# A change to a kernel

A Trainium2 kernel in raw Bass for eight cores. Each change is traced through the code before it is run; then its result is given, and at the end why.

## The inputs

From the reference program:

~~~python
kernel_name = 'mk_prb_d1_jaxref_r8_a3f553'
~~~

The reference program's inputs, by name, type and shape, before any split over the cores:

~~~text
L0_attn_hidden_states: float32 [2, 2048, 128]
L0_attn_Wqkv: float32 [128, 384]
L0_attn_bqkv: float32 [384]
L0_attn_Wout: float32 [128, 128]
L0_attn_bout: float32 [128]
L0_ffn_Wqkv: float32 [6, 128, 3072]
L0_ffn_q_scale: float32 [6, 64]
L0_ffn_k_scale: float32 [6, 64]
L0_ffn_Wo: float32 [6, 1024, 128]
L0_ffn_ln_g: float32 [6, 128]
L0_ffn_ln_b: float32 [6, 128]
L0_ffn_W1: float32 [6, 128, 682]
L0_ffn_b1: float32 [6, 682]
L0_ffn_W2: float32 [6, 341, 128]
L0_ffn_b2: float32 [6, 128]
~~~

## The kernel

This version passes the check below. Parts that the changes do not touch are left out, as marked.

~~~python
import math
from collections import namedtuple
from contextlib import ExitStack
import numpy as np
import concourse.bass as bass
from concourse import mybir
P = 128
BATCH, SEQ, D = 2, 2048, 128
DEPTH, HEADS, DH = 6, 16, 64
INNER = HEADS * DH
WIN = 32
WINS = P // WIN
HALF = DH // 2
# ... lines 14 to 17 left out
NH, NDH, NM = 16, 8, 64
NL = SEQ // NM
PINV_ITERS = 6
PAIRS = NH // 2
EPS = 1e-5
# ... lines 23 to 28 left out
LOCAL = HALO_TILES + SLAB_TILES
# ... lines 30 to 33 left out
LN_TILES = BT + LOCAL
CHUNK = 4 * P
CHUNKS = SEQ // CHUNK
UH = HEADS // 2
UW = UH * DH
UP = UH // 2
R_SCALE = 256.0
# ... lines 41 to 44 left out
C_IDENT = C_ROT + 4 * LOCAL * DH
# ... lines 46 to 64 left out
    half = np.arange(0, DH, 2, dtype=np.float32)
# ... lines 66 to 74 left out
    for k, tab in enumerate([cos * sc * QK_SCALE, sin * sc * QK_SCALE, cos / sc, sin / sc]):
# ... lines 76 to 91 left out
def after(eng, sem, n):
    if n >= 0:
        eng.wait_ge(sem, n + 1)
# ... lines 95 to 104 left out
def program(nc, hid, slab, a_wqkv, a_bqkv, a_wout, a_bout, wqkv, q_scale, k_scale, wo, ln_g, ln_b, w1, b1, w2, b2,
# ... lines 106 to 110 left out
    with ctx:
        def sb(name, shape, dt=fp32, scope=ctx):
            return scope.enter_context(nc.sbuf_tensor(name, shape, dt))
        def sem(name):
            return ctx.enter_context(nc.semaphore(name))
        psum = ctx.enter_context(nc.psum_tensor("psum", [P, 8 * 512], fp32))
        bank = [psum[:, i * 512:(i + 1) * 512] for i in range(8)]
# ... lines 118 to 121 left out
        ident = consts[:, C_IDENT:C_IDENT + P]
# ... lines 123 to 131 left out
        def rows(h):
            return slice(64 * h, 64 * h + 64)
# ... lines 134 to 137 left out
        wo_sb = sb("wo_sb", [P, HEADS // 2, D])
        tab = sb("tab", [P, 2, 4, LOCAL, DH])
        w_in = [sem("w_in0"), sem("w_in1")]
        wo_in, w1_in, w2_in = sem("wo_in"), sem("w1_in"), sem("w2_in")
        w_high, w_low, f_tab = (sem(n) for n in ("w_high", "w_low", "f_tab"))
# ... lines 143 to 149 stand in the diff
            sp.dma_start(w2_sb[:, 0:2, :], w2[layer, 0:2 * P, :].rearrange("(c p) n -> p c n", p=P)).then_inc(w2_in, 16)
            sp.dma_start(w2_sb[0:FROWS[2], 2, :], w2[layer, 2 * P:FF, :]).then_inc(w2_in, 16)
        def make_table(layer, k):
            for hf in range(2):
                dst, src = slice(hf * HALF, (hf + 1) * HALF), (hf + k) % 2
# ... lines 155 to 162 left out
        with ExitStack() as ny:
# ... lines 164 to 177 left out
            zb = sb("zb", [P, PAIRS, 2 * NDH], scope=ny)
# ... lines 179 to 183 left out
            with ExitStack() as scope:
                xtok = sb("xtok", [P, LN_TILES, D], scope=scope)
                stats = sb("stats0", [P, LN_TILES, 6], scope=scope)
                small = sb("small0", [P, 6, LN_TILES], scope=scope)
                xn = sb("xn0", [P, 2, 4, D], scope=scope)
# ... lines 189 to 191 left out
                STATS = 7
                x_first, x_zero, s_newton = sem("x_first"), sem("x_zero"), sem("s_newton")
                with nc.Block() as block:
# ... lines 195 to 242 left out
                    def _(dve):
                        mean, var, diff, r, sq = (small[:, k, :] for k in (0, 1, 2, 4, 5))
                        def moments(n):
                            first, end = BATCHES[n]
                            b, done = slice(first, end), STATS * n + end
# ... lines 248 to 357 left out
                    def _(pe):
# ... lines 359 to 375 left out
                        for n, (first, count) in enumerate(GROUPS):
# ... lines 377 to 383 left out
                            if n == len(GROUPS) - 1:
# ... lines 385 to 387 left out
                                for k in range(2):
                                    nc.tensor.matmul(bank[2 + 2 * k][:, 0:NM], aw[:, k * D:(k + 1) * D], xl[:, :], start=True, stop=True)\
                                        .then_inc(a_lp, 1)
                            step(lambda k: plain_unit(n - 1 - k) if 0 <= n - 1 - k < CHUNKS else None)
                        pe.wait_ge(s_put, len(GROUPS))
# ... lines 393 to 402 stand in the diff
                p3T = sb("p3T", [P, 2, CHUNK], scope=inner)
                nmx, nm2 = sb("nmx", [P, 2], scope=inner), sb("nm2", [P, 2, 2], scope=inner)
                sum3, sum1, rsum3 = (sb("sum3", [P, 2, 2], scope=inner), sb("sum1", [P, 2], scope=inner),
# ... lines 406 to 409 left out
                b_s, b_half, b_max, b_e, b_sum, b_rs, b_z, b_tr, b_u, b_zT, b_ztr, b_pick = (
                    sem(n) for n in ("b_s", "b_half", "b_max", "b_e", "b_sum", "b_rs", "b_z", "b_tr", "b_u", "b_zT", "b_ztr", "b_pick"))
                b_pT_act, b_pT_dve = sem("b_pT_act"), sem("b_pT_dve")
# ... lines 413 to 421 stand in the diff
                        s2 = bank[7][:, 0:PAIRS * NM].rearrange("p (n m) -> p n m", m=NM)
                        nc.vector.tensor_reduce(pick[:, :, :], ident.rearrange("p (g a c) -> p a c g", g=4, a=2), AX.X, ALU.add)\
# ... lines 424 to 426 left out
                        def landmarks_max():
                            dve.wait_ge(c_x, 1)
                            dve.wait_ge(c_s, 1)
                            nc.vector.tensor_reduce(m2[:, :], s2, AX.X, ALU.max).then_inc(c_x, 1)
                            dve.wait_ge(c_x, 2)
                            nc.vector.tensor_tensor(e2[:, :, :], s2, m2[:, :].unsqueeze(2).broadcast_to([P, PAIRS, NM]),
                                                    ALU.subtract).then_inc(c_x, 1)
                        def landmarks_norm():
                            dve.wait_ge(c_x, 4)
                            nc.vector.tensor_reduce(d2[:, :], e2[:, :, :], AX.X, ALU.add).then_inc(c_x, 1)
# ... lines 437 to 447 stand in the diff
                                after(dve, b_max, u.g - 2)
                                for h in range(2):
                                    after(dve, b_s, 2 * u.g + h)
                                    nc.vector.tensor_reduce(nm2[:, u.slot, h:h + 1], s3[h], AX.X, ALU.max, negate=True).then_inc(b_half, 1)
# ... lines 452 to 508 left out
                    def _(pe):
# ... lines 510 to 540 left out
                        def step(at):
# ... lines 542 to 566 left out
                            if u:
# ... lines 568 to 572 left out
                                products(u, 2)
# ... lines 574 to 597 stand in the diff
                            v = viT if it else x2T
                            for g in range(GR):
                                after(pe, i_v, n + g)
                                product(bank[2 * g], v, x2, g).then_inc(i_kv, 1)
                                product(bank[2 * g + 1], x2, v, g).then_inc(i_kvt, 1)
                            for g in range(GR):
                                after(pe, i_kvT, n + g)
                                after(pe, i_t1, n + g)
                                product(bank[2 * g], kvT, ti, g).then_inc(i_a, 1)
                            for g in range(GR):
                                after(pe, i_t2, n + g)
                                product(bank[2 * g], kvT, ti, g).then_inc(i_b, 1)
                            for g in range(GR):
                                after(pe, i_t3, n + g)
# ... lines 612 to 619 stand in the diff
                        for i in range(2, PIECES):
# ... lines 621 to 623 left out
                    def _(pool):
                        nc.gpsimd.memset(yp[:, :, :], 0.0).then_inc(y_zero, 1)
                        for i in range(PIECES):
# ... lines 627 to 630 left out
                            nc.gpsimd.tensor_tensor(wqkv_lo[:, 0, c], stage[:, i % 2, :], wqkv_hi[:, 0, c], ALU.subtract).then_inc(w_low, 1)
# ... lines 632 to 635 left out
                    def _(dve):
                        for it in range(PINV_ITERS):
                            n = GR * it
                            for k, (ready, done) in enumerate(((i_kv, i_t1), (i_a, i_t2), (i_b, i_t3))):
                                for g in range(GR):
# ... lines 641 to 647 stand in the diff
                        nc.vector.tensor_copy(yp[:, :, 0:2 * NDH], bank[0][:, 0:PAIRS * 2 * NDH].rearrange("p (n c) -> p n c", c=2 * NDH))
                    @block.scalar
# ... lines 650 to 656 stand in the diff
                                after(act, i_kvt, n + g)
                                nc.scalar.copy(kvT[:, g, :, :], lane(2 * g + 1)).then_inc(i_kvT, 1)
                            for g in range(GR):
                                after(act, i_vn, n + g)
                                nc.scalar.mul(viT[:, g, :, :], lane(2 * g + 1), 0.25).then_inc(i_v, 1)
        with ExitStack() as scope:
            def buf(name, shape, dt=fp32):
                return sb(name, shape, dt, scope)
            xs_hi, xs_lo = buf("xs_hi", [P, 2, P], part), buf("xs_lo", [P, 2, P], part)
# ... lines 666 to 685 stand in the diff
            hb = buf("hb", [P, FK, P])
            TABLE_AT = {1: (0,), 8: (1,), 9: (2, 3)}
            OWN_START = N_UNITS
            p1 = buf("p1", [P, 2, NH, NM])
            p1T = buf("p1T", [P, PAIRS, P])
            oTa = buf("oTa", [P, P])
# ... lines 692 to 704 stand in the diff
            den_done, rden_ready, p_ready = sem("den_done"), sem("rden_ready"), sem("p_ready")
            pT_mm, pT_ready, av_mm, oT_ready = (sem(n) for n in ("pT_mm", "pT_ready", "av_mm", "oT_ready"))
# ... lines 707 to 714 stand in the diff
            bA, bT, bS, bX, bO, bY, bF = bank[0:2], bank[2], bank[3], bank[4], bank[5], bank[6], bank[7]
            s1 = psum[:, 0:NH * NM].rearrange("p (h m) -> p h m", m=NM)
# ... lines 717 to 724 left out
            with nc.Block() as block:
                @block.sync
                def _(sp):
                    def step(at, own):
# ... lines 729 to 744 left out
                        if u and u.half == 1:
# ... lines 746 to 751 left out
                            for x in range(2):
                                tok, by_win = vtok[:, u.slot, x, :, :, :], v2[x * 64:x * 64 + 2 * WIN, u.slot, :, :, :, :]
                                sp.dma_start(by_win[WIN:2 * WIN, 0, :, :, :], tok[0:WIN, :, :, :]).then_inc(v2_ready[u.slot], 16)
                                for w in range(1, WINS):
                                    sp.dma_start(by_win[:, w, :, :, :], tok[(w - 1) * WIN:(w + 1) * WIN, :, :, :])\
                                        .then_inc(v2_ready[u.slot], 16)
                    pipeline(step)
                @block.gpsimd
                def _(pool):
                    nc.gpsimd.memset(vtok[:, 1, :, :, :, :], 0.0)
                    nc.gpsimd.memset(kb[:, :, :, P:P + WIN], 0.0).then_inc(init, 1)
                    def step(at, own):
                        t = own(1)
                        if t is not None:
                            after(pool, d_rd, t)
                            nc.gpsimd.tensor_tensor(p1[:, t % 2, :, :], p1[:, t % 2, :, :],
# ... lines 768 to 780 stand in the diff
                                s = u.g - 2 * FIRST[layer - 1]
                                c = slice((s - 2) * PIECE, (s - 1) * PIECE)
                                if 2 <= s <= PIECES + 1:
                                    pool.wait_ge(w_high, PIECES * layer + s - 1)
                                    nc.gpsimd.tensor_tensor(wqkv_lo[:, layer % 2, c], stage[:, s % 2, :], wqkv_hi[:, layer % 2, c],
                                                            ALU.subtract).then_inc(w_low, 1)
                                for k in TABLE_AT.get(s, ()):
                                    after(pool, k_used, final_unit(layer - 2))
# ... lines 789 to 800 stand in the diff
                            after(pool, v_mm, 2 * (u.n - 2) + 1)
                            nc.gpsimd.tensor_tensor(xs_lo[:, u.slot, :], xa[:, u.t * P:(u.t + 1) * P], xs_hi[:, u.slot, :],
                                                    ALU.subtract).then_inc(xs_low, 1)
                        u = at(2)
                        if u:
                            after(pool, rden_ready, u.g)
                            nc.gpsimd.tensor_tensor(e[:, u.half, :, :], e[:, u.half, :, :],
                                                    rden[:, u.half, :].unsqueeze(2).broadcast_to([P, UH, 2 * WIN]),
                                                    ALU.mult).then_inc(p_ready, 1)
                    pipeline(step)
                @block.scalar
                def _(act):
                    def step(at, own):
# ... lines 814 to 844 left out
                        if u:
                            after(act, sub_done, u.g)
# ... lines 847 to 859 stand in the diff
                            after(act, f2_val, u.n - 1)
                            nc.scalar.activation(xnT[:, :], bF[:, P:2 * P], ACT.Identity,
                                                 scale=par[:, u.layer, B_G:B_G + 1], bias=par[:, u.layer, B_B:B_B + 1]).then_inc(f2_xT, 1)
                        u = at(3)
# ... lines 864 to 872 stand in the diff
                            after(act, y_mm, u.n - 2)
                            nc.scalar.copy(oT[:, u.slot, u.half, :, :], bO[:, :].rearrange("p (c q) -> p c q", c=4)).then_inc(oT_ready, 1)
# ... lines 875 to 879 left out
                        if t is not None:
                            after(act, d_tr, t)
                            after(act, d_o, t - 1)
                            nc.scalar.copy(p1T[:, :, :], psum[:, 2 * 512:4 * 512].rearrange("p (n c) -> p n c", n=PAIRS)).then_inc(d_pT, 1)
# ... lines 884 to 920 left out
                        if u:
                            for layer in range(1, DEPTH):
                                s = u.g - 2 * FIRST[layer - 1]
                                c = slice((s - 1) * PIECE, s * PIECE)
                                if 1 <= s <= PIECES:
                                    act.wait_ge(w_in[(s - 1) % 2], 16 * (PIECES // 2 * layer + (s - 1) // 2 + 1))
                                    after(act, v_mm, final_unit(layer - 2))
                                    nc.scalar.copy(wqkv_hi[:, layer % 2, c], stage[:, (s - 1) % 2, :]).then_inc(w_high, 1)
                    pipeline(step)
                @block.vector
                def _(dve):
                    s_view = bS[:, :].rearrange("p (h c) -> p h c", c=2 * WIN)
                    def add_to_stream(source, t, done, scalar, op0):
                        for h in range(2):
                            dst = xa[rows(h), t * P + h:(t + 1) * P + h]
# ... lines 936 to 943 stand in the diff
                        if u and u.half == 1:
# ... lines 945 to 947 left out
                            else:
                                for h in range(2):
                                    dst = xa[rows(h), u.t * P + h:(u.t + 1) * P + h]
# ... lines 951 to 969 left out
                        if u:
                            after(dve, max_done, u.g)
                            after(dve, pT_mm, u.g - 2)
                            nc.vector.tensor_tensor(e[:, u.half, :, :], s_view, sm[:, u.half, :].unsqueeze(2).broadcast_to([P, UH, 2 * WIN]),
                                                    ALU.subtract).then_inc(sub_done, 1)
                        t = own(2)
                        if t is not None:
                            after(dve, d_y, t)
                            nc.vector.tensor_tensor(att[:, t, :], bS[:, 0:D], att[:, t, :], ALU.add).then_inc(d_add, 1)
                        t = own(0)
                        if t is not None:
# ... lines 981 to 983 left out
                            after(dve, d_max, t)
# ... lines 985 to 1005 stand in the diff
                        if v and v.half == 1:
                            after(dve, f2_y, v.n)
                            y2 = bY[:, P:2 * P]
                            if v.n < HALO_TILES:
                                add_to_stream(y2, v.t, f2_halo, earlier, ALU.mult)
                                dve.wait_ge(f2_halo, 2)
                                for h in range(2):
                                    dst = xa[rows(h), v.t * P + h:(v.t + 1) * P + h]
                                    last = nc.vector.tensor_scalar(dst, dst, par_halo[rows(h), :], None, ALU.add)
# ... lines 1015 to 1030 stand in the diff
                            after(dve, k_sq, u.g)
# ... lines 1032 to 1045 stand in the diff
                        t = own(0)
                        if t is not None:
                            after(dve, d_e, t)
                            after(dve, d_rd, t - 1)
                            nc.vector.tensor_reduce(d1[:, :], p1[:, t % 2, :, :], AX.X, ALU.add).then_inc(d_sum, 1)
# ... lines 1051 to 1087 stand in the diff
                def _(pe):
                    def project(u, out_bank, first, done):
# ... lines 1090 to 1092 left out
                        nc.tensor.matmul(out_bank, xs_lo[:, u.slot, :], wqkv_hi[:, lb, c], start=False, stop=True).then_inc(done, 1)
                    def up(u, dst, first, done):
# ... lines 1095 to 1099 left out
                        last.then_inc(done, 1)
                    def step(at, own):
                        u = at(2)
                        if u:
                            after(pe, qb_ready, u.g)
                            after(pe, kb_ready, u.g)
                            after(pe, sub_done, u.g - 1)
                            nc.tensor.matmul(bS[:, :], identb[:, :], mask[:, 0 if u.t == HALO_TILES else 1, :], start=True, stop=True)
# ... lines 1108 to 1116 stand in the diff
                            after(pe, v_raw, N_UNITS - 1)
                            after(pe, k_used, N_UNITS - 1)
# ... lines 1119 to 1124 left out
                        if t is not None:
                            after(pe, d_oT, t)
                            nc.tensor.matmul(bS[:, 0:D], oTa[:, :], awout[:, :], start=True, stop=True).then_inc(d_y, 1)
# ... lines 1128 to 1157 left out
                        if u:
# ... lines 1159 to 1162 left out
                            last.then_inc(qT_mm, 1)
                        u = at(8)
                        if u and u.half == 1:
# ... lines 1166 to 1171 left out
                                                        start=(k == 0), stop=(k == FK - 1))
# ... lines 1173 to 1192 stand in the diff
                            after(pe, kb_ready, N_UNITS - 1)
# ... lines 1194 to 1206 left out
                        if u:
                            after(pe, kn_ready, u.g)
                            after(pe, qb_ready, u.g)
                            for c in range(UP):
                                last = nc.tensor.transpose(bT[:, c * P:(c + 1) * P], qkn[:, 1, 2 * c:2 * c + 2, :].rearrange("p a d -> p (a d)"), ident)
# ... lines 1212 to 1218 stand in the diff
                                after(pe, f2_res, u.n - 2)
                            for c in range(4):
                                last = nc.tensor.matmul(bY[:, 0:P], wo_sb[:, u.half * 4 + c, :], oT[:, u.slot, u.half, c, :],
# ... lines 1222 to 1243 left out
            with nc.Block() as block:
# ... lines 1245 to 1252 left out
                def _(dve):
                    for h in range(2):
                        after(dve, fin_mm, h)
                        dst = att[:, :, 64 * h:64 * h + 64]
# ... lines 1257 to 1279 left out
        before = np.zeros((max(-start, 0), D), x.dtype)
# ... lines 1281 to 1294 left out
~~~

## The check

Each version is built for the chip and then run in the instruction-level simulator with its race detector on. The run must end, and the outputs must be finite and agree with the reference within bounds. A version can fail by a data race, a semaphore race, a deadlock, NaN or inf, wrong values, a read of memory that it has not written, or a refusal by the build. The simulator fills memory that was never written with NaN and refuses most reads of bytes that still belong to an earlier tile. The race detector takes semaphore waits and drains, with what follows from them, as order. Queue order serves between TensorE's matmuls and transposes, except in the row-tile case below; on another engine it does not order a compute instruction's write after an earlier compute instruction's read, whatever the distance. It also counts as data races, when nothing orders them, two engines on one PSUM bank and 32-partition quadrant, reads included; two matmuls from different row tiles of one tiling mode into one bank and quadrant; and two Pool instructions in which different Q7 cores both read or both write the same 16 partitions, the cores being counted from each operand's start partition. A wait on an engine's compute instruction covers its earlier compute instructions. Most reads of SBUF or PSUM bytes last written under another tensor's name are refused, padding included.

## Change 1, to the kernel above

~~~diff
--- before.py
+++ after.py
@@ -143,7 +143,9 @@
         def load_wqkv(sp, layer, i):
             sp.dma_start(stage[:, i % 2, :], wqkv[layer, :, i * PIECE:(i + 1) * PIECE]).then_inc(w_in[i % 2], 16)
         def load_wo(sp, layer):
-            sp.dma_start(wo_sb[:, :, :], wo[layer, :, :, :]).then_inc(wo_in, 16)
+            for x in range(2):
+                for h in range(2):
+                    sp.dma_start(wo_sb[rows(x), h:HEADS // 2:2, :], wo[layer, rows(h), x:HEADS // 2:2, :]).then_inc(wo_in, 16)
         def load_w1(sp, layer):
             sp.dma_start(w1_sb[:, layer % 2, :], w1[layer, :, :]).then_inc(w1_in, 16)
         def load_w2(sp, layer):
@@ -393,10 +395,10 @@
                         for k, c in enumerate(Q_PARTS):
                             nc.tensor.matmul(bank[k][:, 0:c.stop - c.start], aw[:, 0:D], xq[:, c], start=True, stop=True).then_inc(a_q, 1)
             GR, PER = 4, PAIRS // 4
-            x2 = sb("x2", [P, GR, PER, P], scope=ny)
+            x2 = sb("x2", [P, GR, PER, NM], scope=ny)
             e2 = sb("e2", [P, PAIRS, NM], scope=ny)
             m2, d2 = sb("m2", [P, PAIRS], scope=ny), sb("d2", [P, PAIRS], scope=ny)
-            idc = sb("idc", [P, 3, P], scope=ny)
+            idc = sb("idc", [P, 3, NM], scope=ny)
             c_s, c_x = sem("c_s"), sem("c_x")
             with ExitStack() as inner:
                 p3 = sb("p3", [P, 2, SEQ], scope=inner)
@@ -413,9 +415,9 @@
                 with nc.Block() as block:
                     @block.gpsimd
                     def _(pool):
-                        nc.gpsimd.memset(x2[:, :, :, :], 0.0)
                         for k, v in enumerate((7.0, 15.0, 13.0)):
-                            last = nc.gpsimd.tensor_scalar(idc[:, k, :], ident, v, None, ALU.mult)
+                            for h in range(2):
+                                last = nc.gpsimd.tensor_scalar(idc[rows(h), k, :], ident[rows(h), rows(h)], v, None, ALU.mult)
                         last.then_inc(c_x, 1)
                     @block.vector
                     def _(dve):
@@ -437,11 +439,8 @@
                             dve.wait_ge(c_x, 5)
                             nc.vector.reciprocal(m2[:, :], d2[:, :]).then_inc(c_x, 1)
                             dve.wait_ge(c_x, 6)
-                            x2f = x2[:, :, :, :].rearrange("p g j c -> p (g j) c")
-                            for h in range(2):
-                                nc.vector.tensor_tensor(x2f[rows(h), :, 64 * h:64 * h + 64], e2[rows(h), :, :],
-                                                        m2[rows(h), :].unsqueeze(2).broadcast_to([64, PAIRS, NM]),
-                                                        ALU.mult).then_inc(c_x, 1)
+                            nc.vector.tensor_tensor(x2[:, :, :, :].rearrange("p g j c -> p (g j) c"), e2[:, :, :],
+                                                    m2[:, :].unsqueeze(2).broadcast_to([P, PAIRS, NM]), ALU.mult).then_inc(c_x, 1)
                         def step(at):
                             u = at(0)
                             if u:
@@ -574,24 +573,27 @@
                                 products(u, 3)
                         run_steps(step, PAIRS, 2, plain_unit)
             with ExitStack() as inner:
-                x2T, viT, kvT, ti = (sb(n, [P, GR, PER, P], scope=inner) for n in ("x2T", "viT", "kvT", "ti"))
+                x2T, viT, kvT, ti = (sb(n, [P, GR, PER, NM], scope=inner) for n in ("x2T", "viT", "kvT", "ti"))
                 c_xT = sem("c_xT")
                 i_v, i_kv, i_kvt, i_kvT, i_t1, i_a, i_t2, i_b, i_t3, i_vn = (
                     sem(n) for n in ("i_v", "i_kv", "i_kvt", "i_kvT", "i_t1", "i_a", "i_t2", "i_b", "i_t3", "i_vn"))
                 y_mm_a, y_zero = sem("y_mm_a"), sem("y_zero")
                 with nc.Block() as block:
                     def lane(b):
-                        return bank[b][:, 0:PER * P].rearrange("p (j c) -> p j c", j=PER)
+                        return bank[b][:, 0:PER * NM].rearrange("p (j c) -> p j c", j=PER)
                     def product(out_bank, left_T, right, g):
                         for j in range(PER):
-                            last = nc.tensor.matmul(out_bank[:, j * P:(j + 1) * P], left_T[:, g, j, :], right[:, g, j, :],
-                                                    start=True, stop=True)
+                            for h in range(2):
+                                last = nc.tensor.matmul(out_bank[rows(h), j * NM:(j + 1) * NM], left_T[rows(h), g, j, :],
+                                                        right[rows(h), g, j, :], start=True, stop=True)
                         return last
                     @block.tensor
                     def _(pe):
                         for g in range(GR):
                             for j in range(PER):
-                                last = nc.tensor.transpose(bank[2 * g][:, j * P:(j + 1) * P], x2[:, g, j, :], ident)
+                                for h in range(2):
+                                    last = nc.tensor.matmul(bank[2 * g][rows(h), j * NM:(j + 1) * NM], x2[rows(h), g, j, :],
+                                                            ident[rows(h), rows(h)], start=True, stop=True)
                             last.then_inc(c_xT, 1)
                         for it in range(PINV_ITERS):
                             n = GR * it
@@ -612,8 +614,9 @@
                                 product(bank[2 * g + 1], ti, v, g).then_inc(i_vn, 1)
                         after(pe, i_v, GR * PINV_ITERS + GR - 1)
                         for m in range(PAIRS):
-                            last = nc.tensor.matmul(bank[0][:, m * 2 * NDH:(m + 1) * 2 * NDH], viT[:, m // PER, m % PER, :],
-                                                    zb[:, m, :], start=True, stop=True)
+                            for h in range(2):
+                                last = nc.tensor.matmul(bank[0][rows(h), m * 2 * NDH:(m + 1) * 2 * NDH],
+                                                        viT[rows(h), m // PER, m % PER, :], zb[rows(h), m, :], start=True, stop=True)
                         last.then_inc(y_mm_a, 1)
                     @block.sync
                     def _(sp):
@@ -641,7 +644,7 @@
                                     after(dve, ready, n + g)
                                     if k == 0:
                                         after(dve, i_vn, n + g - GR)
-                                    nc.vector.tensor_tensor(ti[:, g, :, :], idc[:, k, :].unsqueeze(1).broadcast_to([P, PER, P]),
+                                    nc.vector.tensor_tensor(ti[:, g, :, :], idc[:, k, :].unsqueeze(1).broadcast_to([P, PER, NM]),
                                                             lane(2 * g), ALU.subtract).then_inc(done, 1)
                         dve.wait_ge(y_mm_a, 1)
                         dve.wait_ge(y_zero, 1)
@@ -650,7 +653,7 @@
                     def _(act):
                         for g in range(GR):
                             after(act, c_xT, g)
-                            nc.scalar.copy(x2T[:, g, :, :], bank[2 * g][:, 0:PER * P].rearrange("p (j c) -> p j c", j=PER)).then_inc(i_v, 1)
+                            nc.scalar.copy(x2T[:, g, :, :], lane(2 * g)).then_inc(i_v, 1)
                         for it in range(PINV_ITERS):
                             n = GR * it
                             for g in range(GR):
@@ -666,20 +669,20 @@
             sq = buf("sq", [P, 2 * UW])
             ss0, ss = buf("ss0", [P, 2 * UH]), buf("ss", [P, 2, 2 * UH])
             lns, r0 = buf("lns", [P, 2 * UH]), buf("r0", [P, 2, 2 * UH])
-            r1, r = buf("r1", [P, 2 * UH]), buf("r", [P, 2, 2 * UH])
-            rc, rs = (buf(n, [P, 2, 2, UH, DH]) for n in ("rc", "rs"))
+            r1, r2, r = buf("r1", [P, 2 * UH]), buf("r2", [P, 2 * UH]), buf("r", [P, 2, 2 * UH])
+            rc, rs = (buf(n, [P, 2, 2, UH, 2, HALF]) for n in ("rc", "rs"))
             qkn = buf("qkn", [P, 2, UH, DH])
-            qb = buf("qb", [P, UP, WINS, 2, WIN])
+            qb = buf("qb", [P, UP, P])
             kb = buf("kb", [P, 2, UP, WIN + P])
             vtok = buf("vtok", [P, 2, 2, 2, 4, DH])
             v2 = buf("v2", [P, 2, WINS, 2, 4, DH])
             sm = buf("sm", [P, 2, UH])
             e = buf("e", [P, 2, UH, 2 * WIN])
             den, rden = buf("den", [P, UH]), buf("rden", [P, 2, UH])
-            pT = buf("pT", [P, 2, 4, 4, 2, WIN])
+            pT = buf("pT", [P, 2, 4, P])
             oT = buf("oT", [P, 2, 2, 4, P])
             stats, mv, ve = buf("stats", [P, 2, 6]), buf("mv", [P, 2, 2]), buf("ve", [P, 2, 1])
-            lv, v0, v1, vr = (buf(n, [P, 2, 1]) for n in ("lv", "v0", "v1", "vr"))
+            lv, v0, v1, v2n, vr = (buf(n, [P, 2, 1]) for n in ("lv", "v0", "v1", "v2n", "vr"))
             xn = buf("xn", [P, P])
             xnT = buf("xnT", [P, P])
             ge = buf("ge", [P, FK, P])
@@ -692,13 +695,13 @@
             m1, d1, rd1 = buf("m1", [P, NH]), buf("d1", [P, NH]), buf("rd1", [P, 2, NH])
             d_s, d_max, d_sub, d_e, d_sum, d_rd, d_n, d_tr, d_pT, d_o, d_oT, d_y, d_add = (sem(n) for n in (
                 "d_s", "d_max", "d_sub", "d_e", "d_sum", "d_rd", "d_n", "d_tr", "d_pT", "d_o", "d_oT", "d_y", "d_add"))
-            init, zeros = sem("init"), sem("zeros")
+            init = sem("init")
             xs_high, xs_low = sem("xs_high"), sem("xs_low")
             q_mm, k_mm, v_mm = sem("q_mm"), sem("k_mm"), sem("v_mm")
             q_sq, k_sq, v_raw = sem("q_sq"), sem("k_sq"), sem("v_raw")
             ss_sum, ss_ready, ln_done, r0_ready = (sem(n) for n in ("ss_sum", "ss_ready", "ln_done", "r0_ready"))
-            nt_sq, nt_half, r_ready = sem("nt_sq"), sem("nt_half"), sem("r_ready")
-            q_used, k_used, rot_ready = sem("q_used"), sem("k_used"), sem("rot_ready")
+            nt_sq, nt_half, nt_sum, r_ready = sem("nt_sq"), sem("nt_half"), sem("nt_sum"), sem("r_ready")
+            q_used, k_used, rot_q, rot_k = sem("q_used"), sem("k_used"), sem("rot_q"), sem("rot_k")
             qn_ready, kn_ready, qT_mm, kT_mm = sem("qn_ready"), sem("kn_ready"), sem("qT_mm"), sem("kT_mm")
             qb_ready, halo_ready, kb_ready = sem("qb_ready"), sem("halo_ready"), sem("kb_ready")
             s_mm, max_done, sub_done, e_ready = (sem(n) for n in ("s_mm", "max_done", "sub_done", "e_ready"))
@@ -707,8 +710,8 @@
             y_mm, y_used = sem("y_mm"), sem("y_used")
             v2_ready = [sem("v2_ready0"), sem("v2_ready1")]
             v2_tail = sem("v2_tail")
-            f1_mm, f1_stat, f1_mv, f1_ve, f1_ln, f1_r0, f1_nt, f1_r = (
-                sem(n) for n in ("f1_mm", "f1_stat", "f1_mv", "f1_ve", "f1_ln", "f1_r0", "f1_nt", "f1_r"))
+            f1_mm, f1_stat, f1_mv, f1_ve, f1_ln, f1_r0, f1_nt, f1_ns, f1_r = (
+                sem(n) for n in ("f1_mm", "f1_stat", "f1_mv", "f1_ve", "f1_ln", "f1_r0", "f1_nt", "f1_ns", "f1_r"))
             f2_norm, f2_tr, f2_xT = (sem(n) for n in ("f2_norm", "f2_tr", "f2_xT"))
             f2_gate, f2_val, f2_gelu, f2_h, f2_y, f2_halo, f2_res = (
                 sem(n) for n in ("f2_gate", "f2_val", "f2_gelu", "f2_h", "f2_y", "f2_halo", "f2_res"))
@@ -768,13 +771,42 @@
                                                     rd1[:, t % 2, :].unsqueeze(2).broadcast_to([P, NH, NM]), ALU.mult).then_inc(d_n, 1)
                         u = at(1)
                         if u:
+                            h = u.half
+                            after(pool, r0_ready, u.g)
+                            after(pool, r_ready, u.g - 1)
+                            nc.gpsimd.tensor_tensor(r1[:, :], r0[:, h, :], r0[:, h, :], ALU.mult).then_inc(nt_sq, 1)
+                            after(pool, nt_sq, u.g)
+                            nc.gpsimd.tensor_tensor(r2[:, :], r1[:, :], ss[:, h, :], ALU.mult).then_inc(nt_half, 1)
+                            after(pool, nt_half, u.g)
+                            nc.gpsimd.tensor_scalar(r1[:, :], r2[:, :], -0.5 * R_SCALE ** 2, 1.5, ALU.mult, ALU.add).then_inc(nt_sum, 1)
+                            after(pool, nt_sum, u.g)
+                            after(pool, kn_ready, u.g - 2)
+                            nc.gpsimd.tensor_tensor(r[:, h, :], r1[:, :], r0[:, h, :], ALU.mult).then_inc(r_ready, 1)
+                        u = at(1)
+                        if u:
                             after(pool, r_ready, u.g)
-                            after(pool, rot_ready, u.g)
+                            after(pool, rot_q, u.g)
+                            after(pool, qT_mm, u.g - 1)
+                            nc.gpsimd.tensor_tensor(qkn[:, 0, :, :], rc[:, u.half, 0, :, :, :].rearrange("p h f d -> p h (f d)"),
+                                                    r[:, u.half, 0:UH].unsqueeze(2).broadcast_to([P, UH, DH]), ALU.mult).then_inc(qn_ready, 1)
+                        u = at(1)
+                        if u:
+                            after(pool, r_ready, u.g)
+                            after(pool, rot_k, u.g)
                             after(pool, kT_mm, u.g - 1)
-                            for k, done in enumerate((qn_ready, kn_ready)):
-                                nc.gpsimd.tensor_tensor(qkn[:, k, :, :], rc[:, u.half, k, :, :],
-                                                        r[:, u.half, k * UH:(k + 1) * UH].unsqueeze(2).broadcast_to([P, UH, DH]),
-                                                        ALU.mult).then_inc(done, 1)
+                            nc.gpsimd.tensor_tensor(qkn[:, 1, :, :], rc[:, u.half, 1, :, :, :].rearrange("p h f d -> p h (f d)"),
+                                                    r[:, u.half, UH:2 * UH].unsqueeze(2).broadcast_to([P, UH, DH]), ALU.mult).then_inc(kn_ready, 1)
+                        u = at(6)
+                        if u and u.half == 1:
+                            i = u.slot
+                            after(pool, f1_r0, u.n)
+                            after(pool, f1_r, u.n - 2)
+                            nc.gpsimd.tensor_scalar(v1[:, i, :], v0[:, i, :], v0[:, i, :], ve[:, i, :], ALU.mult, ALU.mult).then_inc(f1_nt, 1)
+                            after(pool, f1_nt, u.n)
+                            nc.gpsimd.tensor_scalar(v2n[:, i, :], v1[:, i, :], -0.5, 1.5, ALU.mult, ALU.add).then_inc(f1_ns, 1)
+                            after(pool, f1_ns, u.n)
+                            after(pool, f2_norm, u.n - 2)
+                            nc.gpsimd.tensor_scalar(vr[:, i, :], v2n[:, i, :], v0[:, i, :], None, ALU.mult).then_inc(f1_r, 1)
                         u = at(0)
                         if u:
                             for layer in range(1, DEPTH):
@@ -789,12 +821,21 @@
                                     make_table(layer, k)
                         u = at(0)
                         if u:
-                            for k, used in enumerate((q_used, k_used)):
-                                after(pool, used, u.g)
-                                for hf in range(2):
-                                    dst = rc[:, u.half, k, :, hf * HALF:(hf + 1) * HALF]
-                                    last = nc.gpsimd.tensor_tensor(dst, dst, rs[:, u.half, k, :, (1 - hf) * HALF:(2 - hf) * HALF], ALU.add)
-                            last.then_inc(rot_ready, 1)
+                            after(pool, q_used, u.g)
+                            whole = rc[:, u.half, 0, :, :, :].rearrange("p h f d -> p (h f d)")
+                            nc.gpsimd.tensor_tensor(whole, whole, rs[:, u.half, 0, :, :, :].rearrange("p h f d -> p (h f d)"), ALU.add)\
+                                .then_inc(rot_q, 1)
+                        u = at(0)
+                        if u:
+                            after(pool, k_used, u.g)
+                            whole = rc[:, u.half, 1, :, :, :].rearrange("p h f d -> p (h f d)")
+                            nc.gpsimd.tensor_tensor(whole, whole, rs[:, u.half, 1, :, :, :].rearrange("p h f d -> p (h f d)"), ALU.add)\
+                                .then_inc(rot_k, 1)
+                        u = at(0)
+                        if u:
+                            after(pool, ss_sum, u.g)
+                            after(pool, nt_half, u.g - 2)
+                            nc.gpsimd.tensor_scalar(ss[:, u.half, :], ss0[:, :], 1e-24, None, ALU.max).then_inc(ss_ready, 1)
                         u = at(-1)
                         if u and u.half == 0:
                             after(pool, xs_high, u.n)
@@ -847,13 +888,9 @@
                             nc.scalar.activation(e[:, u.half, :, :], e[:, u.half, :, :], ACT.Exp).then_inc(e_ready, 1)
                         u = at(1)
                         if u:
-                            act.wait_ge(zeros, 1)
                             after(act, qT_mm, u.g)
                             after(act, s_mm, u.g - 1)
-                            for hp in range(2):
-                                last = nc.scalar.copy(qb[rows(hp), :, :, hp, :],
-                                                      bT[rows(hp), :].rearrange("p (c w q) -> p c w q", c=UP, w=WINS))
-                            last.then_inc(qb_ready, 1)
+                            nc.scalar.copy(qb[:, :, :], bT[:, :].rearrange("p (c q) -> p c q", c=UP)).then_inc(qb_ready, 1)
                         u = at(7)
                         if u and u.half == 1:
                             after(act, f2_tr, u.n)
@@ -864,9 +901,7 @@
                         if u:
                             after(act, pT_mm, u.g)
                             after(act, av_mm, u.g - 2)
-                            for x in range(2):
-                                last = nc.scalar.copy(pT[rows(x), u.half, :, :, x, :], bX[rows(x), :].rearrange("p (i j q) -> p i j q", i=4, j=4))
-                            last.then_inc(pT_ready, 1)
+                            nc.scalar.copy(pT[:, u.half, :, :], bX[:, :].rearrange("p (i j) -> p i j", i=4)).then_inc(pT_ready, 1)
                         u = at(4)
                         if u:
                             after(act, av_mm, u.g)
@@ -936,8 +971,6 @@
                             last = nc.vector.scalar_tensor_tensor(out=dst, in0=source[rows(h), :], scalar=scalar[rows(h), :], in1=dst,
                                                                   op0=op0, op1=ALU.add)
                         last.then_inc(done, 1)
-                    nc.vector.memset(qb[:, :, :, :, :], 0.0)
-                    nc.vector.memset(pT[:, :, :, :, :, :], 0.0).then_inc(zeros, 1)
                     nc.vector.tensor_tensor(par_halo[:, :], par[:, 0, B_B2:B_B2 + 1], earlier, ALU.mult).then_inc(f2_halo, 1)
                     def step(at, own):
                         u = at(6)
@@ -985,21 +1018,22 @@
                             after(dve, d_tr, t - 2)
                             nc.vector.tensor_tensor(p1[:, t % 2, :, :], s1, m1[:, :].unsqueeze(2).broadcast_to([P, NH, NM]), ALU.subtract)\
                                 .then_inc(d_sub, 1)
-                        u, f = at(0), at(6)
-                        f = f if f and f.half == 1 else None
                         def rotate(u, k, source, ready, done):
-                            by_head = source.rearrange("p (h d) -> p h d", d=DH)
+                            by_head = source.rearrange("p (h f d) -> p h f d", f=2, d=HALF)
                             dve.wait_ge(f_tab, 4 * (u.layer + 1))
                             after(dve, ready, u.g)
                             after(dve, kn_ready, u.g - 2)
-                            for out, i in ((rc, 2 * k), (rs, 2 * k + 1)):
-                                last = nc.vector.tensor_tensor(out[:, u.half, k, :, :], by_head,
-                                                               tab[:, u.layer % 2, i, u.t:u.t + 1, :].broadcast_to([P, UH, DH]), ALU.mult)
+                            for out, i in ((rc[:, u.half, k, :, :, :], 2 * k), (rs[:, u.half, k, :, ::-1, :], 2 * k + 1)):
+                                last = nc.vector.tensor_tensor(out, by_head,
+                                                               tab[:, u.layer % 2, i, u.t:u.t + 1, :].rearrange("p t (f d) -> p t f d", f=2)
+                                                               .broadcast_to([P, UH, 2, HALF]), ALU.mult)
                             last.then_inc(done, 1)
-                        if f:
-                            after(dve, f1_mm, f.n)
-                            after(dve, f1_mv, f.n - 2)
-                            nc.vector.bn_stats(stats[:, f.slot, :], bF[:, 0:P]).then_inc(f1_stat, 1)
+                        u = at(6)
+                        if u and u.half == 1:
+                            after(dve, f1_mm, u.n)
+                            after(dve, f1_mv, u.n - 2)
+                            nc.vector.bn_stats(stats[:, u.slot, :], bF[:, 0:P]).then_inc(f1_stat, 1)
+                        u = at(0)
                         if u:
                             rotate(u, 0, bA[0][:, :], q_sq, q_used)
                         v = at(8)
@@ -1015,16 +1049,19 @@
                                 last.then_inc(f2_res, 1)
                             else:
                                 add_to_stream(y2, v.t, f2_res, par[:, v.layer, B_B2:B_B2 + 1], ALU.add)
-                        if f:
-                            after(dve, f1_stat, f.n)
-                            after(dve, f2_norm, f.n - 2)
-                            nc.vector.bn_aggr(mv[:, f.slot, :], stats[:, f.slot, :]).then_inc(f1_mv, 1)
+                        u = at(6)
+                        if u and u.half == 1:
+                            after(dve, f1_stat, u.n)
+                            after(dve, f2_norm, u.n - 2)
+                            nc.vector.bn_aggr(mv[:, u.slot, :], stats[:, u.slot, :]).then_inc(f1_mv, 1)
+                        u = at(0)
                         if u:
                             rotate(u, 1, bA[1][:, :], k_sq, k_used)
-                        if f:
-                            after(dve, f1_mv, f.n)
-                            after(dve, f1_nt, 2 * (f.n - 2) + 1)
-                            nc.vector.tensor_scalar(ve[:, f.slot, :], mv[:, f.slot, 1:2], EPS, None, ALU.add).then_inc(f1_ve, 1)
+                        u = at(6)
+                        if u and u.half == 1:
+                            after(dve, f1_mv, u.n)
+                            after(dve, f1_nt, 2 * (u.n - 2))
+                            nc.vector.tensor_scalar(ve[:, u.slot, :], mv[:, u.slot, 1:2], EPS, None, ALU.add).then_inc(f1_ve, 1)
                         u = at(0)
                         if u:
                             after(dve, q_sq, u.g)
@@ -1032,14 +1069,13 @@
                             after(dve, ss_ready, u.g - 1)
                             nc.vector.tensor_reduce(ss0[:, :], sq[:, :].rearrange("p (h d) -> p h d", d=DH), AX.X, ALU.add)\
                                 .then_inc(ss_sum, 1)
-                            after(dve, ss_sum, u.g)
-                            after(dve, nt_half, u.g - 2)
-                            nc.vector.tensor_scalar(ss[:, u.half, :], ss0[:, :], 1e-24, None, ALU.max).then_inc(ss_ready, 1)
                         u = at(2)
                         if u:
                             after(dve, e_ready, u.g)
                             after(dve, rden_ready, u.g - 1)
                             nc.vector.tensor_reduce(den[:, :], e[:, u.half, :, :], AX.X, ALU.add).then_inc(den_done, 1)
+                        u = at(2)
+                        if u:
                             after(dve, den_done, u.g)
                             after(dve, p_ready, u.g - 2)
                             nc.vector.reciprocal(rden[:, u.half, :], den[:, :]).then_inc(rden_ready, 1)
@@ -1051,37 +1087,11 @@
                             after(dve, d_sum, t)
                             after(dve, d_n, t - 2)
                             nc.vector.reciprocal(rd1[:, t % 2, :], d1[:, :]).then_inc(d_rd, 1)
-                        u, f = at(0), at(6)
-                        f = f if f and f.half == 1 else None
-                        if u:
-                            h = u.half
-                            after(dve, r0_ready, u.g)
-                            after(dve, r_ready, u.g - 1)
-                            nc.vector.tensor_tensor(r1[:, :], r0[:, h, :], r0[:, h, :], ALU.mult).then_inc(nt_sq, 1)
-                        if f:
-                            i = f.slot
-                            after(dve, f1_r0, f.n)
-                            nc.vector.tensor_tensor(v1[:, i, :], v0[:, i, :], v0[:, i, :], ALU.mult).then_inc(f1_nt, 1)
-                        if u:
-                            after(dve, nt_sq, u.g)
-                            nc.vector.scalar_tensor_tensor(out=r1[:, :], in0=r1[:, :], scalar=-0.5 * R_SCALE ** 2,
-                                                           in1=ss[:, h, :], op0=ALU.mult, op1=ALU.mult).then_inc(nt_half, 1)
-                        if f:
-                            after(dve, f1_nt, 2 * f.n)
-                            nc.vector.scalar_tensor_tensor(out=v1[:, i, :], in0=v1[:, i, :], scalar=-0.5, in1=ve[:, i, :], op0=ALU.mult,
-                                                           op1=ALU.mult).then_inc(f1_nt, 1)
-                        if u:
-                            after(dve, nt_half, u.g)
-                            after(dve, kn_ready, u.g - 2)
-                            nc.vector.scalar_tensor_tensor(out=r[:, h, :], in0=r1[:, :], scalar=1.5, in1=r0[:, h, :],
-                                                           op0=ALU.add, op1=ALU.mult).then_inc(r_ready, 1)
-                        if f:
-                            after(dve, f1_nt, 2 * f.n + 1)
-                            nc.vector.scalar_tensor_tensor(out=vr[:, i, :], in0=v1[:, i, :], scalar=1.5, in1=v0[:, i, :], op0=ALU.add,
-                                                           op1=ALU.mult).then_inc(f1_r, 1)
-                            after(dve, f1_r, f.n)
-                            after(dve, f2_tr, f.n - 1)
-                            nc.vector.tensor_scalar(xn[:, :], bF[:, 0:P], mv[:, i, 0:1], vr[:, i, :], ALU.subtract, ALU.mult)\
+                        u = at(6)
+                        if u and u.half == 1:
+                            after(dve, f1_r, u.n)
+                            after(dve, f2_tr, u.n - 1)
+                            nc.vector.tensor_scalar(xn[:, :], bF[:, 0:P], mv[:, u.slot, 0:1], vr[:, u.slot, :], ALU.subtract, ALU.mult)\
                                 .then_inc(f2_norm, 1)
                     pipeline(step)
                 @block.tensor
@@ -1108,9 +1118,11 @@
                             for c in range(UP):
                                 for w in range(WINS):
                                     i = ((c // 2 * 2 + w // 2) * 2 + c % 2) * 2 * WIN
-                                    last = nc.tensor.matmul(
-                                        bS[rows(w % 2), i:i + 2 * WIN], qb[:, c, w, :, :].rearrange("p a q -> p (a q)"),
-                                        kb[:, u.half, c, w * WIN:w * WIN + 2 * WIN], start=False, stop=True, skip_group_check=True)
+                                    for a in range(2):
+                                        at_row = (w % 2 * 2 + a) * WIN
+                                        last = nc.tensor.matmul(
+                                            bS[at_row:at_row + WIN, i:i + 2 * WIN], qb[rows(a), c, w * WIN:(w + 1) * WIN],
+                                            kb[rows(a), u.half, c, w * WIN:w * WIN + 2 * WIN], start=False, stop=True, skip_group_check=True)
                             last.then_inc(s_mm, 1)
                         t = own(0)
                         if t is not None:
@@ -1173,20 +1185,21 @@
                             last.then_inc(f2_y, 1)
                         u = at(4)
                         if u:
-                            pe.wait_ge(zeros, 1)
                             after(pe, pT_ready, u.g)
                             pe.wait_ge(v2_ready[u.slot], V2_TILE * (u.n // 2 + 1))
                             pe.wait_ge(v2_tail, V2_TAIL * (u.n + 1))
                             after(pe, oT_ready, u.g - 1)
                             if at(8) and at(8).half == 1:
                                 after(pe, f2_h, at(8).n)
-                            by_pair = bO[:, :].rearrange("p (a x w q) -> p a x w q", a=2, x=2, w=WINS)
+                            by_head = bO[:, :].rearrange("p (a h w q) -> p a h w q", a=2, h=2, w=WINS)
                             for a in range(2):
                                 for w in range(WINS):
                                     for h in range(2):
-                                        last = nc.tensor.matmul(
-                                            by_pair[rows(h), a, :, w, :], v2[:, u.slot, w, u.half, a * 2 + h, :],
-                                            pT[:, u.half, a * 2 + w // 2, w % 2 * 2 + h, :, :], start=True, stop=True)
+                                        j = (w % 2 * 2 + h) * WIN
+                                        for x in range(2):
+                                            last = nc.tensor.matmul(
+                                                by_head[rows(x), a, h, w, :], v2[rows(x), u.slot, w, u.half, a * 2 + h, :],
+                                                pT[rows(x), u.half, a * 2 + w // 2, j:j + WIN], start=True, stop=True)
                             last.then_inc(av_mm, 1)
                         t = own(1)
                         if t is not None:
@@ -1212,7 +1225,7 @@
                             last.then_inc(kT_mm, 1)
                         u = at(5)
                         if u:
-                            pe.wait_ge(wo_in, 16 * (u.layer + 1))
+                            pe.wait_ge(wo_in, 64 * (u.layer + 1))
                             after(pe, oT_ready, u.g)
                             if u.half == 0:
                                 after(pe, y_used, u.n - 1)
~~~

### Trace

**Step 1. The diff, hunk by hunk.**
- `load_wo`: one DMA becomes four, permuting halves; `wo_in` gains 64 per layer.
- `x2`, `idc`: last dim 128 becomes 64. The Pool memset of `x2` goes; `idc` is filled by halves.
- Landmark norm: two products become one, so `c_x` gains one less.
- `x2T, viT, kvT, ti`, `lane`, `product`, the transpose and the final product: 64x64 blocks on `rows(h)`.
- `ti` and `x2T` copies: shapes follow.
- `rc, rs` gain a half axis; `qb`, `pT` lose zero blocks; `r2`, `v2n` are new.
- Semaphores: `zeros` and `rot_ready` go; `nt_sum`, `rot_q`, `rot_k`, `f1_ns` come.
- Pool: both Newton chains, separate q and k norms, separate rotation adds and the `ss` clamp.
- ACT: plain copies into `qb` and `pT`. DVE: memsets and Newton chains go, `rotate` writes `rs` reversed, and the `f1_nt` wait index changes.
- PE: scores and AV by 64-row tiles; the `wo_in` wait uses 64.

**Step 2. The `wo` permutation.** AV used to write `by_pair[rows(h), a, :, w, :]`, that is, partition (h, d) and column block (a, x). It now writes `by_head[rows(x), a, h, w, :]`, partition (x, d) and block (a, h). The load puts `wo[layer, rows(h), x::2]` into `wo_sb[rows(x), h::2]`, which is the same exchange. Four DMAs give 64, and `pe.wait_ge(wo_in, 64 * (u.layer + 1))` waits for all of them. Layer 0 waits for 64, layer 5 for 384. The line that holds back the next layer's load is left out.

**Step 3. `c_x` with one product.** Pool's last `idc` write gives 1, the max 2, the subtraction 3, an unseen step 4, the sum 5, the reciprocal 6, the product 7. The printed waits are 1, 2, 4, 5 and 6, so none needs the old 8. `x2` holds 4*2*64 = 512 values per partition and the product writes 8*64 = 512, so the removed memset leaves nothing unwritten.

**Step 4. Pool halves of `idc`.** Could cores clash? With h=0 core 0 writes partitions 0–15; with h=1, counted from partition 64, core 0 writes 64–79. The three k trips repeat the same mapping on disjoint columns. No two cores share partitions here.

**Step 5. Row tiles in the inverse.** `out_bank[rows(h), ...]` from `left_T[rows(h), ...]` keeps row tile 0 in quadrants 0–1 and row tile 1 in 2–3. For g=0, j=0 and 1, columns 0–63 and 64–127 are written, and `lane` reads columns 0–127. The increment sits on the last matmul, and the Trainium skill's TensorE page states that matmuls finish in program order. The final product with `zb[rows(h), m, :]` equals the old block-diagonal one.

**Step 6. Scores.** `at_row = (w % 2 * 2 + a) * WIN`: a=0 gives partitions 0 and 64, a=1 gives 32 and 96. Row tile 0 therefore owns quadrants 0 and 2, row tile 1 owns 1 and 3, with no shared quadrant. The 128-row mask matmul sets the bits with `start=True`, then each block accumulates. Output partition (w%2, a, q) equals the old one. Start partitions 0/32/64/96 are the legal ones in the skill.

**Step 7. AV and removed `zeros`.** x selects rows 0–63 or 64–127 for both operands and output. `j = (w % 2 * 2 + h) * WIN` selects the block formerly indexed by `w % 2 * 2 + h`. `qb` and `pT` are copied whole, and both printed waits on `zeros` are gone with the memset.

**Step 8. Rotation.** Output position f of `::-1` lands at `rs[1-f]`, so `rc[f] + rs[f]` gives x[f]cos + x[1-f]·tab[1-f], the old sum. The operand has three free dims. Pool waits `q_used`/`k_used`, then the norm waits `rot_q`/`rot_k`, one increment each per unit.

**Step 9. The q/k Newton chain on Pool.** `r1`: squared, read into `r2`, rewritten after `nt_half`, read for `r`; the next unit waits `r_ready, u.g - 1`. `r[h]` waits `kn_ready, u.g - 2`, which covers the earlier q read on the queue. `ss` waits `nt_half, u.g - 2`. The counts are one per unit. The algebra is r0(1.5 - 0.5·R²·r0²·ss), as before.

**Step 10. The `f1` chain.** Increments per tile on Pool: `tensor_scalar(v1...)` gives `f1_nt` 1, `v2n` gives `f1_ns` 1, `vr` gives `f1_r` 1. The removed DVE chain raised `f1_nt` twice per tile. Pool's own wait is `after(pool, f1_nt, u.n)`, which matches one per tile. Does DVE's wait match? It reads `after(dve, f1_nt, 2 * (u.n - 2))`, and `after` waits for n+1, so DVE needs 2n-3.
- n=0, 1: negative index, no wait.
- n=2: needs 1, given by tile 0.
- n=3: needs 3, given by tiles 0, 1, 2.
- n=4: needs 5, while tiles 0–3 give 4. The fifth increment is tile 4's own.
- A last trip such as n=20 would need 37 against 20.

**Step 11. Can tile 4's increment come first?** Pool's `v1` for n=4 waits `f1_r0, u.n`, that is 5. `v0` is made on ACT from `ve` through `lv`; those lines are left out, but `f1_r0` for tile 4 needs tile 4's `ve`. The instruction that writes that `ve` and raises `f1_ve` is the one standing behind DVE's wait for 5. DVE waits on Pool, Pool on ACT, ACT on DVE. The count of tiles goes well past 4: `u.n` runs over all layers, six deep. No other printed line raises `f1_nt`.

**Step 12. Pool order.** Pool waits `f1_r0` at step offset 6 before `ss_ready` at offset 0; whether ACT takes these in a compatible order is left out, and the finding does not need it.

**Step 13. Weighing.** The matmul layouts, row tiles and the q/k chain hold on the printed lines. The halved `f1_nt` count against a doubled index blocks DVE at the fifth tile on every schedule. A refusal of the reversed slice or of Pool pointer scalars is a smaller risk. The forecast is a deadlock.

Verdict before the run: it deadlocks (chance of passing: 4 in 100).

### Result

The version deadlocked.

~~~text
DeadlockException: Deadlock detected!
simulate(): machine quiescent with 6 timeline(s) still parked — deadlock:
  Core 0: PL waits for ACT, ACT waits for DVE, DVE waits for PL.
  Core 0: PL is stuck at I-3167 (EventSemaphore, just before kernel.py:804): f1_r0 (Sem227) is 4 and must be >= 5. ACT I-5397 (Activation, kernel.py:931) would add 1, but comes 3 instructions after I-5393, where ACT is stuck; 26 more instructions would add to it.
  Core 0: ACT is stuck at I-5393 (EventSemaphore, just before kernel.py:928): f1_ve (Sem225) is 4 and must be >= 5. DVE I-8055 (TensorScalarPtr, kernel.py:1064) would add 1, but DVE is stuck at it; 26 more instructions would add to it.
  Core 0: DVE is stuck at I-8055 (TensorScalarPtr, kernel.py:1064): f1_nt (Sem228) is 4 and must be >= 5. PL I-3168 (TensorScalarPtr, kernel.py:804) would add 1, but comes 1 instruction after I-3167, where PL is stuck; 26 more instructions would add to it.
  Core 0: SP is stuck at I-2292 (DMACopy, kernel.py:144): w_low (Sem117) is 13 and must be >= 14. PL I-3175 (TensorTensor, kernel.py:817) would add 1, but comes 5 instructions after I-3167, where PL is stuck; 22 more instructions would add to it.
  Core 0: PE is stuck at I-11594 (EventSemaphore, just before kernel.py:1101): xs_low (Sem180) is 8 and must be >= 9. PL I-3185 (TensorTensor, kernel.py:843) would add 1, but comes 11 instructions after I-3167, where PL is stuck; 22 more instructions would add to it.
~~~

## Trying a fix

Step 10 found this fault: DVE's `after(dve, f1_nt, 2 * (u.n - 2))` needs 5 at tile 4, where the message shows `f1_nt` at 4. Step 11's ring matches the rest: PL waits on `f1_r0`, ACT on `f1_ve`, each 4 against 5. The index must count once per tile.

~~~diff
--- before.py
+++ after.py
@@ -1061,5 +1061,5 @@
                         if u and u.half == 1:
                             after(dve, f1_mv, u.n)
-                            after(dve, f1_nt, 2 * (u.n - 2))
+                            after(dve, f1_nt, u.n - 2)
                             nc.vector.tensor_scalar(ve[:, u.slot, :], mv[:, u.slot, 1:2], EPS, None, ALU.add).then_inc(f1_ve, 1)
                         u = at(0)
~~~

Tile n now waits for n-1 increments, all from tiles up to n-2, so the ring opens. The wait still covers Pool's last read of `ve` in that slot, and ACT's read precedes it through `f1_r0`. No space or count changes. The remaining risk is a second fault past tile 4, or a left-out ACT wait on `v0` that suited the old chain; the printed waits show neither. Chance of passing: 85 in 100.

The patched version passed the check.

The run confirms the count: with one index per tile the simulator reaches the end with outputs in bounds; it was not run on a chip. The patch cures the fault, adds no order beyond what rewriting a `ve` slot needs, and gives up no part of the change. It does not show that the left-out ACT wait on `v0` is the tightest possible, only that no deadlock or race was reported. No other printed wait on `f1_nt` needs mending.

## Why change 1 failed

The rule is that a wait may ask only for increments that can come before it. Before the change the guard on `ve` was `after(dve, f1_nt, 2 * (f.n - 2) + 1)`, and the DVE chain raised `f1_nt` twice per tile. Tile n then needed 2n-2 increments, exactly what the tiles up to n-2 supply. The rule is arithmetic in the code. A chip would hang too (not run): the Trainium skill's page on debugging hangs names unsatisfiable semaphore waits as a cause.

The trace in hindsight. The forecast of a deadlock was right, and step 10 decided it. One detail of step 10 is off: n=20 is not a last trip. The message's 4 + 1 + 26 increments make 31 tiles, so the last is n=30, which would need 57 against 30.

Step 11 rested partly on left-out ACT lines, the link from `ve` to `f1_r0`; the message settles it by naming where ACT is stuck. Step 3 took the fourth `c_x` increment from an unseen line, and step 2 left the reload guard of `wo_sb` open. Step 12 left open whether ACT takes `f1_r0` and `ss_ready` in an order compatible with Pool's. The patched version passes with those lines untouched, which settles all three for the simulator, along with the reversed slice and the Pool scalar operands in step 13.

To carry over. When a chain moves to another engine and its increments per trip change, recompute every wait on that semaphore as a function of the trip, and compare the needed count with what can be supplied before it. A count that outgrows the supply deadlocks, and one that falls behind it no longer covers the read it guards. Here the index had to lose its factor 2.
